# A change to a kernel

A Trainium2 kernel in Tile. Each change is traced through the code before it is run; then its result is given, and at the end why.

## The inputs

The reference program's inputs, by name, type and shape:

~~~text
L0_attn_x: float32 [2, 1024, 128]
L0_attn_Wq: float32 [128, 128]
L0_attn_Wk: float32 [128, 128]
L0_attn_Wv: float32 [128, 128]
L0_attn_Wo: float32 [128, 128]
L0_attn_W_down_kv: float32 [128, 32]
L0_attn_W_up_k: float32 [32, 128]
L0_attn_W_up_v: float32 [32, 128]
L0_ffn_router_w: float32 [160, 128]
L0_ffn_expert_bias: float32 [160]
L0_ffn_w_gate: float32 [160, 64, 128]
L0_ffn_w_down: float32 [160, 128, 64]
L0_ffn_w_gate_shared: float32 [64, 128]
L0_ffn_w_down_shared: float32 [128, 64]
L1_attn_M_init: float32 [128, 128]
L1_attn_eta_w: float32 [128]
L1_attn_eta_b: float32 [1]
L1_attn_alpha_w: float32 [128]
L1_attn_alpha_b: float32 [1]
L1_attn_gate_w: float32 [128]
L1_attn_gate_b: float32 [1]
L1_attn_vg_w1: float32 [128, 128]
L1_attn_vg_w2: float32 [128, 128]
L1_ffn_gate_w: float32 [8, 128]
L1_ffn_w13_weight: float32 [8, 512, 128]
L1_ffn_w2_weight: float32 [8, 128, 256]
~~~

## The kernel

This version passes the check below. Parts that the changes do not touch are left out, as marked.

~~~python
from contextlib import ExitStack
import concourse.bass as bass
import concourse.tile as tile
from concourse import mybir
from concourse.masks import make_identity
from concourse._compat import with_exitstack
F32 = mybir.dt.float32
I32 = mybir.dt.int32
BF16 = mybir.dt.bfloat16
AF = mybir.ActivationFunctionType
ALU = mybir.AluOpType
AX = mybir.AxisListType
PSUM = bass.MemoryType.PSUM
P = 128
B, S = 2, 1024
T = B * S
NT = T // P
NB = T // 512
NH, HD, DL = 16, 8, 32
NG = NH // 4
KT = S // P
CLAMP = 10000.0
DECAY = 0.01 * 0.01
SCALE = 1.0 / (128.0**0.5 + 1e-08)
NE, INTER0 = 160, 64
ROUTED_SCALE = 2.5
SENT = 12
SOME = 88
MORE = 128
PAGES = NE + MORE
FAR = -3.0e38
ONE = 32 * P * PAGES
ROUND = 1.5 * 2.0**23
CH = 64
NCH = S // CH
NE1, INTER1 = 8, 256
EPS = 1e-05
LIMIT = 2000.0
def attention_general(tc, small, xnT, wq_sb, wk_sb, wv_sb, wdn_sb, wuk_sb, wuv_sb, wo_sb,
                      ident, x_sb, ln_stats):
    nc = tc.nc
    with tc.tile_pool(name="gaw", bufs=1) as aw, tc.tile_pool(name="ga2", bufs=2) as a2, \
            tc.tile_pool(name="gps_s", bufs=2, space=PSUM) as ps_s, \
            tc.tile_pool(name="gps_t", bufs=2, space=PSUM) as ps_t, \
            tc.tile_pool(name="gps_o", bufs=1, space=PSUM) as ps_o, \
            tc.tile_pool(name="gps_m", bufs=1, space=PSUM) as ps_m:
        NF = 2 * S - P
        dec = aw.tile([P, NF], F32, tag="dec", name="dec")
# ... lines 49 to 52 left out
        for b in range(B):
            qT = aw.tile([P, NG, S], F32, tag="qT", name=f"qT_{b}")
            kT = aw.tile([P, NG, S], F32, tag="kT", name=f"kT_{b}")
            vv = aw.tile([P, KT, NG * P], F32, tag="vv", name=f"vv_{b}")
            for blk in range(2):
                cols = slice(b * S + blk * 512, b * S + (blk + 1) * 512)
                own = slice(blk * 512, (blk + 1) * 512)
                for g in range(NG):
                    pq = ps_t.tile([P, 512], F32, tag="t", name="pq")
                    nc.tensor.matmul(pq, wq_sb[:, g, :], xnT[:, cols], start=True, stop=True)
                    nc.scalar.mul(qT[:, g, own], pq, SCALE)
                pkv = ps_m.tile([P, 512], F32, tag="m", name="pkv")
                nc.tensor.matmul(pkv, wk_sb, xnT[:, cols], start=True, stop=False)
                nc.tensor.matmul(pkv, wv_sb, xnT[:, cols], start=False, stop=True)
                kvT = a2.tile([P, 512], F32, tag="kvT", name="kvT")
                nc.vector.tensor_copy(kvT, pkv)
                pl = ps_m.tile([DL, 512], F32, tag="m", name="pl")
                nc.tensor.matmul(pl, wdn_sb, kvT, start=True, stop=True)
                latT = a2.tile([DL, 512], F32, tag="latT", name="latT")
                nc.vector.tensor_copy(latT, pl)
                for g in range(NG):
                    pk = ps_t.tile([P, 512], F32, tag="t", name="pk")
                    nc.tensor.matmul(pk, wuk_sb[:, g, :], latT, start=True, stop=True)
                    nc.vector.tensor_copy(kT[:, g, own], pk)
                for i in range(4):
                    pv = ps_t.tile([P, 512], F32, tag="t", name="pv")
                    nc.tensor.matmul(pv, latT[:, i * P : (i + 1) * P], wuv_sb, start=True, stop=True)
                    nc.scalar.copy(vv[:, 4 * blk + i, :], pv)
            def scores(qt, h, rs):
                g, j = divmod(h, 4)
                rows = slice(32 * j, 32 * j + 32)
                sc = ps_s.tile([P, S], F32, tag="s", name="sc")
# ... lines 85 to 88 left out
                e = a2.tile([P, S], F32, tag="e", name="e", bufs=3)
                nc.vector.tensor_scalar(e, sc, -CLAMP, CLAMP, ALU.max, ALU.min)
                m = small.tile([P, 1], F32, tag="m", name="m")
# ... lines 92 to 94 left out
                nm = small.tile([P, 1], F32, tag="nm", name="nm")
# ... lines 96 to 98 left out
            def turned(e):
                et = a2.tile([P, KT, P], F32, tag="et", name="et", bufs=5)
                for c in range(2):
                    pt = ps_t.tile([P, 4, P], F32, tag="t", name="pt_e")
                    for i in range(4):
                        kt = 4 * c + i
                        nc.tensor.transpose(pt[:, i, :], e[:, kt * P : (kt + 1) * P], ident)
                    nc.scalar.copy(et[:, 4 * c : 4 * c + 4, :], pt)
                return et
            def values(g, o_ps, ets):
                for kt in range(KT):
                    for j in range(4):
                        c = (4 * g + j) * 32
                        nc.tensor.matmul(o_ps[32 * j : 32 * j + 32, g, :], vv[:, kt, c : c + 32],
                                         ets[j][:, kt, :], start=(kt == 0), stop=(kt == KT - 1))
            def projected(qt, o_ps, rs):
                t = b * KT + qt
                ri = small.tile([P, NH], F32, tag="ri", name="ri")
                nc.vector.reciprocal(ri, rs)
                rb = a2.tile([P, NH, 32], F32, tag="rb", name="rb", bufs=1)
                nc.gpsimd.tensor_copy(rb, ri.unsqueeze(2).to_broadcast([P, NH, 32]))
                pr = ps_m.tile([P, NG, P], F32, tag="m", name="pr")
                for g in range(NG):
                    nc.tensor.transpose(pr[:, g, :], rb[:, 4 * g : 4 * g + 4, :], ident)
                r_sb = a2.tile([P, NG, P], F32, tag="r_sb", name="r_sb", bufs=1)
                nc.scalar.copy(r_sb, pr)
                oT = a2.tile([P, NG, P], F32, tag="oT", name="oT")
                nc.vector.tensor_mul(oT, o_ps, r_sb)
                po = ps_m.tile([P, P], F32, tag="m", name="po")
# ... lines 128 to 135 left out
            for n in range(len(todo) + 1):
                if n < len(todo):
                    qt, h = todo[n]
                    if h == 0:
                        state[qt] = (ps_o.tile([P, NG, P], F32, tag="o", name="o_ps"),
                                     small.tile([P, NH], F32, tag="rs", name="rs"), [])
# ... lines 142 to 150 left out
def attention_bounded(tc, small, xnT, wq_sb, wkc, wvc, wo_sb, ident, x_sb, ln_stats,
                      up, dn, oh8, eps_t, route0, scattered):
    nc = tc.nc
    with tc.tile_pool(name="bw", bufs=1) as bw, tc.tile_pool(name="bk", bufs=1) as bk, \
            tc.tile_pool(name="bv", bufs=2) as bv, tc.tile_pool(name="bq", bufs=3) as bq, \
            tc.tile_pool(name="be", bufs=4) as be, tc.tile_pool(name="bo", bufs=2) as bo, \
            tc.tile_pool(name="ps_a", bufs=2, space=PSUM) as ps_a, \
            tc.tile_pool(name="ps_b", bufs=4, space=PSUM) as ps_b, tc.manual_schedule():
        def btile(shape, name):
            return bw.tile(shape, F32, tag=name, name=name)
# ... lines 161 to 165 left out
        vvs = [bv.tile([P, KT, NH + 1, 16], F32, tag="vv", name=f"vv{b}") for b in range(B)]
# ... lines 167 to 172 left out
        def pair(name):
            return ps_a.tile([P, 2, 512], F32, tag="a", name=name)
        def keys(b, g):
            kl[b, g] = bk.tile([P, S], F32, tag=f"kl{g}", name=f"kl{b}{g}")
            ku[b, g] = bk.tile([P, S], F32, tag=f"ku{g}", name=f"ku{b}{g}")
# ... lines 178 to 186 left out
            else:
                for blk in range(2):
                    own = slice(blk * 512, (blk + 1) * 512)
                    raw = bq.tile([P, 512], F32, tag="raw", name="kraw", bufs=2)
# ... lines 191 to 193 left out
        def values(b):
            pv = pair("pv")
            for i in range(KT):
                t = b * KT + i
                nc.tensor.matmul(pv[:, i // 4, (i % 4) * P : (i % 4 + 1) * P],
                                 xnT[:, t * P : (t + 1) * P], wvc, start=True, stop=True)
            for h in range(2):
                nc.scalar.copy(vvs[b][:, 4 * h : 4 * h + 4, 0:NH, 0:HD],
                               pv[:, h, :].rearrange("p (a h d) -> p a h d", a=4, d=HD))
        def second():
            own = x_sb[:, KT:NT, :]
            x1 = be.tile([P, KT, P], F32, tag="e", name="x1")
            nm, r, sq = [bq.tile([P, KT], F32, tag=f"s{n}", name=f"s{n}", bufs=1)
# ... lines 207 to 222 left out
            for blk in range(2):
                pt = ps_b.tile([P, 512], F32, tag="b", name="pt")
# ... lines 225 to 231 left out
        def queries(u):
            b, qb, g = units[u]
            own = slice(qb * 512, (qb + 1) * 512)
            pq = ps_b.tile([P, 512], F32, tag="b", name="pq")
            nc.tensor.matmul(pq, wq_sb[:, g, :], xnT[:, b * S + qb * 512 : b * S + (qb + 1) * 512],
                             start=True, stop=True)
            ql[u] = bq.tile([P, 512], F32, tag="ql", name="ql")
            qu[u] = bq.tile([P, 512], F32, tag="qu", name="qu")
            mp[u] = bq.tile([P, 4, 4, 2], F32, tag="mp", name="mp")
# ... lines 241 to 243 left out
            else:
                raw = bq.tile([P, 512], F32, tag="raw", name="qraw", bufs=2)
# ... lines 246 to 248 left out
        def shift(u):
            pm = ps_b.tile([P, 512], F32, tag="b", name="pm")
            for i in range(4):
                nc.tensor.transpose(pm[:, i * P : (i + 1) * P],
                                    pad[:, i, :, :].rearrange("p a b -> p (a b)"), ident)
            ms = bq.tile([P, 512], F32, tag="raw", name="ms", bufs=2)
            nc.scalar.copy(ms, pm)
            nc.gpsimd.tensor_add(qu[u], qu[u], ms)
            nc.gpsimd.tensor_add(ql[u], ql[u], ms)
        def largest(u, i, half):
# ... lines 259 to 262 left out
            if u == 0 and half:
                sa = [ps_b.tile([P, 512], F32, tag="b", name="sf") for _ in range(2)]
# ... lines 265 to 274 left out
            def after():
                if u == 0 and half:
                    for j in range(2):
                        nc.vector.tensor_reduce(mp[u][:, qt, 2 * half + j : 2 * half + j + 1, kb],
                                                sa[j], AX.X, ALU.max)
                else:
                    nc.vector.tensor_reduce(mp[u][:, qt, 2 * half : 2 * half + 2, kb], pa,
                                            AX.X, ALU.max)
            return todo, after
        def tile_of(u, k):
            return (4 * units[u][1] + k - FIRST) % KT
        FIRST = 4
        def rows_of(half, j):
            return slice(64 * half + 32 * j, 64 * half + 32 * j + 32)
        def other(u):
# ... lines 290 to 299 left out
            eo[u] = be.tile([P, 4, 512], F32, tag="eo", name="eo", bufs=1)
            for half in range(2):
                nc.scalar.activation(eo[u][:, 2 * half : 2 * half + 2, :], ps[half], AF.Exp)
        def exps(u, k, half):
            b, qb, g = units[u]
            kt = tile_of(u, k)
            if half == 1:
                es[u, k] = be.tile([P, 4, 512], F32, tag="e", name="e")
            e = es[u, k]
            ps = [ps_b.tile([P, 512], F32, tag="b", name="sb") for _ in range(2)]
# ... lines 310 to 317 left out
            def after():
                for j in range(2):
                    nc.scalar.activation(e[:, 2 * half + j, :], ps[j], AF.Exp)
            return todo, after
        def whole(u, k):
            cols = slice((k - FIRST) * P, (k - FIRST + 1) * P)
            nc.vector.copy_predicated(es[u, k][:, :, cols],
                                      upp.bitcast(I32).unsqueeze(1).to_broadcast([P, 4, P]),
                                      eo[u][:, :, cols])
        def both(*work):
            work = [w for w in work if w]
            for n in range(0, max((len(w[0]) for w in work), default=0), 2):
                for w in work:
                    for out, lhs, rhs in w[0][n : n + 2]:
                        nc.tensor.matmul(out, lhs, rhs, start=True, stop=True)
            for w in work:
                w[1]()
        def product(u, k):
# ... lines 336 to 338 left out
            o_ps = ps_b.tile([P, 512], F32, tag="b", name="o_ps")
# ... lines 340 to 344 left out
            if k == 1:
                od[u] = bo.tile([P, 512], F32, tag="od", name="od")
                nc.scalar.copy(od[u], o_ps)
            elif k == 2:
                os[u] = bo.tile([P, 512], F32, tag="o", name="o")
# ... lines 350 to 352 left out
            else:
                part = bo.tile([P, 512], F32, tag="part", name="part", bufs=1)
# ... lines 355 to 358 left out
        def sums(u):
            ps = ps_b.tile([P, 512], F32, tag="b", name="ps_r")[:, 0:16]
            for i in range(4):
                nc.tensor.matmul(ps[:, 4 * i : 4 * i + 4], os[u][:, i * P : (i + 1) * P],
                                 ident[:, HD::32], start=True, stop=True)
            ri = bo.tile([P, 16], F32, tag="ri", name="ri")
            nc.vector.reciprocal(ri, ps)
            ris[u] = bo.tile([P, 16, 32], F32, tag="rb", name="rb", bufs=1)
            nc.gpsimd.tensor_copy(ris[u], ri.unsqueeze(2).to_broadcast([P, 16, 32]))
        def divided(u):
            b, qb, g = units[u]
            pd = ps_b.tile([P, 512], F32, tag="b", name="pd")
            for i in range(4):
                nc.tensor.transpose(pd[:, i * P : (i + 1) * P],
                                    ris[u][:, 4 * i : 4 * i + 4, :].rearrange("p a b -> p (a b)"),
                                    ident)
            oT[g] = os[u]
            if g < NG - 1:
                oT[g] = bo.tile([P, 512], F32, tag=f"oT{g}", name=f"oT{g}", bufs=1)
            nc.vector.tensor_mul(oT[g], os[u], pd)
        def projected(u, po):
            b, qb, g = units[u]
            for i in range(4):
                for k in range(NG):
                    nc.tensor.matmul(po[:, i * P : (i + 1) * P], oT[k][:, i * P : (i + 1) * P],
                                     wo_sb[:, k, :], start=(k == 0), stop=(k == NG - 1))
            t = b * KT + 4 * qb
            nc.vector.tensor_add(x_sb[:, t : t + 4, :], x_sb[:, t : t + 4, :],
                                 po.rearrange("p (a b) -> p a b", a=4))
            for i in range(4):
                ln_stats(t + i)
        LEAD, N, U = 11, 9, len(units)
        when = [1, 2, 3, 4, 5, 6, 7, 8, 9, 10, 11, 12, 13, 14, 15, 16]
        routes = [route0(i, lambda name: ps_b.tile([P, 512], F32, tag="b", name=name))
# ... lines 393 to 398 left out
        for s in range(-LEAD, end + 4):
            v, i = divmod(s + LEAD, N)
            u, k = divmod(s, N)
            second = 0 <= s < end and k > 0
            first = v < U and k > 0
            i8 = i - (i > 2)
            if i == 0 and 1 <= v <= U:
                nc.vector.tensor_reduce(pad[:, :, :, HD], mp.pop(v - 1), AX.X, ALU.max, negate=True)
            both(exps(u, k, 1) if second else None, largest(v, i8, 0) if first else None)
            if 0 <= s - 2 < end and 0 <= (s - 2) % N - FIRST < 4:
                whole(*divmod(s - 2, N))
            if 0 <= s - 3 < end and (s - 3) % N:
                product(*divmod(s - 3, N))
            if k == 0 and 0 <= s < end:
                other(u)
            if i == 2 and v + 1 < U:
                queries(v + 1)
            both(exps(u, k, 0) if second else None, largest(v, i8, 1) if first else None)
            if i == 0 and 1 <= v <= U:
                shift(v - 1)
            if k == 5 and 1 <= u < U:
                sums(u - 1)
            if k == 8 and 1 <= u < U:
                divided(u - 1)
            if v == 0 and i != 3:
                next(others, None)
            if v == 0 and i in (3, 8):
                values(i // 8)
            if i == 4 and 0 <= v < NG - 1:
                keys(0, v + 1)
            if k == 4 and 5 <= u < 5 + NG:
                keys(1, u - 5)
            if i == 4 and u - 2 >= 0 and units[u - 2][2] == NG - 1:
                projected(u - 2, pair("po")[:, 0, :])
            for blk in range(NB - 1):
# ... lines 434 to 436 left out
            blk = (s - (N * 5 + 2 + when[-1] + 1)) // (4 * N)
            if 0 <= blk < NB and s < end:
                for g in sent[: blk + 1]:
                    if next(g, sent) is not sent:
                        break
        sums(U - 1)
# ... lines 443 to 448 left out
def model(ctx, tc, x, wq, wk, wv, wo, wdown, wupk, wupv, rw, ebias, wg, wd, wgs, wds,
          m0, etaalpha, eta_b, alpha_b, gw, gate_b, vg1, vg2, gw1, w13, w2, out):
    nc = tc.nc
    const = ctx.enter_context(tc.tile_pool(name="const", bufs=1))
    def cst(shape, name):
        return const.tile(shape, F32, tag=name, name=name)
    def load(ap, shape, name):
        w = cst(shape, name)
        nc.sync.dma_start(w, ap)
        return w
# ... lines 459 to 470 left out
    small = ctx.enter_context(tc.tile_pool(name="small", bufs=4))
    def ln_stats(t):
        st = small.tile([P, 6], F32, tag="st", name=f"st_{t}")
        nc.vector.bn_stats(st, x_sb[:, t, :])
        nc.vector.bn_aggr(mv[:, t, :], st)
    def ln_block(psum, xnT, blk, xn_of):
        pt = psum.tile([P, 4, P], F32, tag="m", name="pt")
        for i in range(4):
            t = 4 * blk + i
            xn = xn_of(t)
            nc.vector.tensor_scalar(xn, x_sb[:, t, :], mv[:, t, 0:1], rstd[:, t : t + 1],
                                    ALU.subtract, ALU.mult)
            nc.tensor.transpose(pt[:, i, :], xn, ident)
        nc.scalar.copy(xnT[:, blk * 512 : (blk + 1) * 512], pt.rearrange("p a b -> p (a b)"))
    fd = ctx.enter_context(tc.tile_pool(name="fd", bufs=1, space=bass.MemoryType.DRAM))
    xs = fd.tile([P * PAGES, P], F32, tag="xs", name="xs")
    ys = fd.tile([P * PAGES, P], F32, tag="ys", name="ys")
    wt = fd.tile([P * NE, P], F32, tag="wt", name="wt")
    l0w = ExitStack()
    rt = l0w.enter_context(tc.tile_pool(name="rt", bufs=1))
    def rtile(shape, name, dtype=F32):
        return rt.tile(shape, dtype, tag=name, name=name)
    U32 = mybir.dt.uint32
    tri = rtile([P, P], "tri", BF16)
    nc.gpsimd.memset(tri, float(PAGES))
    nc.gpsimd.affine_select(tri, tri, [[1, P]], ALU.is_ge, 0.0, base=-1, channel_multiplier=-1)
    nc.vector.scalar_tensor_tensor(tri, ident, float(ONE), tri, ALU.mult, ALU.add)
    consts = []
    for n, value in enumerate((1.0, float(PAGES), PAGES / P, 1.0 / P)):
        consts.append(rtile([P, P], f"const{n}", BF16))
        nc.gpsimd.memset(consts[n], value)
    ones_h, ahead, of_rows, of_cur = consts
    mid = rtile([P, 1], "mid")
    nc.gpsimd.memset(mid, float(P))
    one_e = rtile([P, NE], "one_e")
    nc.gpsimd.memset(one_e, 1.0)
    page = rtile([P, 1], "page")
    nc.gpsimd.iota(page, pattern=[[0, 1]], base=NE, channel_multiplier=1,
                   allow_small_or_imprecise_dtypes=True)
    floor_t = rtile([P, 1], "floor_t")
    nc.gpsimd.memset(floor_t, 1.0 / PAGES - 0.5 - 0.5 / (P * PAGES))
    rows = rtile([P, NE], "rows")
    nc.gpsimd.memset(rows, 0.0)
    cur = rtile([P, NE], "cur")
    nc.gpsimd.iota(cur, pattern=[[1, NE]], base=1, channel_multiplier=0,
                   allow_small_or_imprecise_dtypes=True)
    state = rtile([P, 2, NE], "state", BF16)
    nc.gpsimd.memset(state[:, 0, :], 0.0)
    nc.gpsimd.tensor_scalar(state[:, 1, :], cur, -float(P), None, ALU.add)
    given = rtile([P, 1], "given")
    nc.gpsimd.memset(given, float(NE))
    minus = rtile([P, 1], "minus")
    nc.gpsimd.memset(minus, -1.0)
    idx = rtile([P, NT, 8], "idxu", U32)
    ec = rtile([P, NB], "ec")
    xn_ = [rtile([P, 4, P], f"xn0{i}") for i in range(NB - 1)]
    pr_ = [rtile([P, 4, NE], f"pr{i}") for i in range(NB - 1)]
    key_ = [rtile([P, 4, NE], f"key{i}") for i in range(NB - 1)]
    m8_ = [rtile([P, 4, 8], f"m8{i}") for i in range(NB - 1)]
    m8s_ = [rtile([P, 4, 8], f"m8s{i}") for i in range(NB - 1)]
    x0T = rtile([P, 512], "x0T")
    mask = rtile([P, 4, NE], "mask")
    chosen = rtile([P, 4, NE], "chosen", BF16)
    crossed = rtile([P, 4, NE], "crossed")
    small_e = [rtile([P, NE], f"small_e{n}") for n in range(4)]
    small_t = [rtile([P, 4], f"small_t{n}") for n in range(4)]
    between = rtile([1, 1], "between")
    scatters = []
    def route0(i, psum):
        xn, pr, key, m8, m8s = xn_[i], pr_[i], key_[i], m8_[i], m8s_[i]
        t0 = 4 * i
        var, mean = mv[:, t0 : t0 + 4, 1], mv[:, t0 : t0 + 4, 0]
        q, y, a, nm = small_t
        nc.vector.tensor_scalar(q, var, EPS, None, ALU.add)
        nc.vector.tensor_scalar(y.bitcast(I32), q.bitcast(I32), -0.5, float(0x5F3759DF),
                                ALU.mult, ALU.add)
        nc.vector.tensor_scalar(q, q, -0.5, None, ALU.mult)
        for _ in range(3):
            nc.vector.tensor_mul(a, y, y)
            nc.vector.tensor_mul(a, a, q)
            nc.vector.scalar_tensor_tensor(y, a, 1.5, y, ALU.add, ALU.mult)
        nc.vector.scalar_tensor_tensor(nm, mean, -1.0, y, ALU.mult, ALU.mult)
        yield
        for j in range(4):
            nc.scalar.activation(xn[:, j, :], x_sb[:, t0 + j, :], AF.Identity,
                                 scale=y[:, j : j + 1], bias=nm[:, j : j + 1])
            if j == 1:
                yield
        yield
        pt = psum("pt_r")
        for j in range(4):
            nc.tensor.transpose(pt[:, j * P : (j + 1) * P], xn[:, j, :], ident)
        nc.scalar.copy(x0T, pt)
        yield
        for h in range(2):
            pl = psum("pl_f")[:, 0 : 2 * NE].rearrange("p (a e) -> p a e", a=2)
            for j in range(2):
                k = 2 * h + j
                nc.tensor.matmul(pl[:, j, :], x0T[:, k * P : (k + 1) * P], rw_sb,
                                 start=True, stop=True)
            nc.vector.tensor_add(pr[:, 2 * h : 2 * h + 2, :], pl,
                                 bias_sb.unsqueeze(1).to_broadcast([P, 2, NE]))
            yield
        (nc.gpsimd if i < NB - 1 else nc.vector).tensor_scalar(pr, pr, -80.0, None, ALU.max)
        yield
        nc.scalar.activation(pr, pr, AF.Exp, scale=-1.0)
        nc.scalar.activation(pr, pr, AF.Identity, scale=-1.0, bias=minus)
        yield
        for j in range(4):
            nc.vector.max(m8[:, j, :], pr[:, j, :])
            nc.vector.match_replace(mask[:, j, :], m8[:, j, :], pr[:, j, :], 0.0)
            if j == 1:
                yield
        nc.vector.tensor_scalar(chosen, mask, -0.5, None, ALU.is_ge)
        yield
        pn = psum("pn_r")[:, 0:NE]
        for j in range(4):
# ... lines 588 to 590 left out
        for h in range(2):
# ... lines 592 to 599 left out
            nc.scalar.activation(key[:, own, :], pv, AF.Identity, bias=mid)
            nc.scalar.activation(crossed[:, own, :], pv, AF.Identity, scale=1.0 / (P * PAGES),
                                 bias=floor_t)
            yield
# ... lines 604 to 609 left out
        nc.vector.scalar_tensor_tensor(far, e1, (P * PAGES - 1.0) * 32, more_e,
                                       ALU.add, ALU.subtract)
        nc.vector.tensor_scalar(crossed, crossed, ROUND, -ROUND, ALU.add, ALU.add)
        yield
        step = mask
        nc.vector.scalar_tensor_tensor(step, crossed, 1.0 - P * PAGES,
                                       far.unsqueeze(1).to_broadcast([P, 4, NE]),
                                       ALU.mult, ALU.add)
        nc.vector.scalar_tensor_tensor(step, crossed, 33.0, step, ALU.is_ge, ALU.mult)
        yield
        (nc.gpsimd if i < NB - 1 else nc.vector).tensor_add(key, key, step)
# ... lines 621 to 654 left out
    def scattered(i, first, end):
        for n in range(first, end):
            j, k = divmod(n, 8)
            nc.gpsimd.memset(between, 0.0)
            s = nc.gpsimd.indirect_dma_start(
                xs, bass.IndirectOffsetOnAxis(ap=idx[:, 4 * i + j, k : k + 1], axis=0),
                xn_[i][:, j, :], None).ins
            tc.declare_no_dep(s, group="rows", reason="no row is given out twice")
            tc.add_to_no_dep_group("rows", s)
            scatters.append(s)
            yield
    with tc.tile_pool(name="aw", bufs=1) as aw:
        def aload(ap, shape, name):
            w = aw.tile(shape, F32, tag=name, name=name)
            nc.sync.dma_start(w, ap)
            return w
# ... lines 671 to 697 left out
        ysr = ys.rearrange("(r n) d -> r n d", n=PAGES)
        for i in range(NE + SOME, PAGES, 8):
            nc.sync.dma_start(ysr[:, i : i + 8, :], zeros.unsqueeze(1).to_broadcast([P, 8, P]))
        wtr = wt.rearrange("(e p) c -> p e c", p=P)
# ... lines 702 to 709 left out
        xnT = aw.tile([P, T], F32, tag="xnT", name="xnT")
        wkc = aw.tile([P, NG, P], F32, tag="wkc", name="wkc")
        wvc = aw.tile([P, P], F32, tag="wvc", name="wvc")
        up = aw.tile([P, S], F32, tag="up", name="up")
        dn = aw.tile([P, S], F32, tag="dn", name="dn")
        oh8 = aw.tile([P, 1], F32, tag="oh8", name="oh8")
        with tc.tile_pool(name="a0", bufs=2) as a0, \
                tc.tile_pool(name="ps_0", bufs=2, space=PSUM) as ps_0, tc.manual_schedule():
            def once(shape, name, dtype=F32):
                return a0.tile(shape, dtype, tag=name, name=name, bufs=1)
# ... lines 720 to 732 left out
            pw = ps_0.tile([P, P], F32, tag="m", name="pw")
# ... lines 734 to 737 left out
            pw1 = ps_0.tile([DL, P], F32, tag="m", name="pw1")
# ... lines 739 to 741 left out
            def xn_of(t):
                return a0.tile([P, P], F32, tag="xn", name=f"xn_{t}", bufs=4)
            pwk = ps_0.tile([P, NG * P], F32, tag="w", name="pwk")
            nc.tensor.matmul(pwk, w1T, wuk_sb.rearrange("p a b -> p (a b)"), start=True, stop=True)
            pwv = ps_0.tile([P, P], F32, tag="w", name="pwv")
# ... lines 747 to 782 left out
            pn = ps_0.tile([P, 2 * NH], F32, tag="m", name="pn_w")
# ... lines 784 to 793 left out
            fl = aw.tile([1, 1], I32, tag="fl", name="fl")
# ... lines 795 to 802 left out
        with cond.Else():
            with tc.tile_pool(name="a1", bufs=2) as a1, \
                    tc.tile_pool(name="ps_1", bufs=2, space=PSUM) as ps_1:
# ... lines 806 to 809 left out
                for blk in (2, 3):
                    ln_block(ps_1, xnT, blk,
                             lambda t: a1.tile([P, P], F32, tag="xn", name=f"xn_{t}"))
            attention_general(tc, small, xnT, wq_sb, wk_sb, wv_sb, wdn_sb, wuk_sb, wuv_sb, wo_sb,
                              ident, x_sb, ln_stats)
            with tc.tile_pool(name="ps_r", bufs=4, space=PSUM) as ps_r:
                for i in range(NB - 1):
                    for _ in route0(i, lambda name: ps_r.tile([P, 512], F32, tag="r", name=name)):
# ... lines 818 to 820 left out
    with tc.tile_pool(name="fw", bufs=1) as fw, tc.tile_pool(name="fs", bufs=3) as fs, \
            tc.tile_pool(name="ps_g", bufs=4, space=PSUM) as ps_g, \
            tc.tile_pool(name="ps_o", bufs=1, space=PSUM) as ps_o, \
            tc.tile_pool(name="ps_s", bufs=3, space=PSUM) as ps_s:
        def ftile(shape, name):
            return fw.tile(shape, F32, tag=name, name=name)
        def side(shape, name):
            return ps_s.tile(shape, F32, tag="s", name=name)
        cD1 = fd.tile([KT, NE1 * B * P], F32, tag="cD1", name="cD1")
        l0b = ExitStack()
        l0p = l0b.enter_context(tc.tile_pool(name="l0p", bufs=1))
        wg_sb = l0p.tile([P, NE * INTER0], F32, tag="wg_sb", name="wg_sb")
        nq = NE * INTER0 // 4
        wdr = wd.rearrange("(n p) d -> p n d", p=P)
        wd_sb = l0p.tile([P, NE // 2, P], F32, tag="wd_sb", name="wd_sb")
        last_of = []
        for a, shape in ((xn_, [P, 4, P]), (pr_, [P, 4, NE]), (key_, [P, 4, NE]), (m8_, [P, 4, 8]),
                         (m8s_, [P, 4, 8])):
            a.append(ftile(shape, f"last{len(last_of)}"))
            last_of.append(a)
        sh_ = ExitStack()
        sh = sh_.enter_context(tc.tile_pool(name="sh", bufs=1))
        def shared(i):
            t0 = 4 * i
            pt = side([P, 4, P], "pt")
            for j in range(4):
                nc.tensor.transpose(pt[:, j, :], xn_[i][:, j, :], ident)
            xT = sh.tile([P, 512], F32, tag="xsh", name="xsh", bufs=3)
            nc.scalar.copy(xT, pt.rearrange("p a b -> p (a b)"))
            yield
            g_ps = ps_g.tile([INTER0, 512], F32, tag="g", name="gs_ps")
            nc.tensor.matmul(g_ps, wgs_sb, xT, start=True, stop=True)
            hh = sh.tile([INTER0, 512], F32, tag="hsh", name="hsh", bufs=1)
            nc.scalar.activation(hh, g_ps, AF.Silu)
            po = side([P, 4, P], "po_s")
            for j in range(4):
                nc.tensor.matmul(po[:, j, :], hh[:, j * P : (j + 1) * P], wds_sb,
                                 start=True, stop=True)
            nc.vector.tensor_add(x_sb[:, t0 : t0 + 4, :], x_sb[:, t0 : t0 + 4, :], po)
            yield
        widx = fw.tile([P, MORE], U32, tag="widx", name="widx")
        count = fw.tile([1, 1], I32, tag="count", name="count")
        erow = fw.tile([1, MORE], I32, tag="erow", name="erow")
        def further():
            e1 = fs.tile([P, 1], F32, tag="e1", name="e1")
            left = fs.tile([P, NB], F32, tag="left", name="left")
            nc.vector.scalar_tensor_tensor(left, ec, NE - 0.5, ec, ALU.is_lt, ALU.mult,
                                           accum_out=e1)
            eb = fs.tile([P, P], F32, tag="eb", name="eb", bufs=1)
            nc.vector.tensor_copy(eb, e1.to_broadcast([P, P]))
            pe = side([P, P], "pe_r")
            nc.tensor.matmul(pe, eb, ident, start=True, stop=True)
            nc.vector.tensor_scalar(erow, pe[0:1, :], float(P), None, ALU.mult)
            nc.vector.tensor_scalar(widx, pe, float(P), prow, ALU.mult, ALU.add)
            nc.vector.tensor_scalar(count, given[0:1, :], -float(NE), None, ALU.add)
        xsr = xs.rearrange("(r n) d -> r n d", n=PAGES)
        GP = 8
        xg, hg, wx_g = {}, {}, {}
        def fetched(n):
            xp = p3.tile([P, GP, P], F32, tag="xp", name="xp")
            ld = nc.sync.dma_start(xp, xsr[:, n * GP : (n + 1) * GP, :]).ins
            for s in scatters:
                tc.add_manual_dep(ld, s.name, mybir.DependencyInfo(mybir.DependencyClass.Sync,
                                                                   mybir.DependencyReason.DATA),
                                  reason="rows of the page")
            xg[n] = xp
            if n * GP >= NE and n not in wx_g:
                wx = p3.tile([P, GP, P], F32, tag="wx", name="wx", bufs=2)
                for q in range(GP):
                    c = n * GP + q - NE
                    nc.gpsimd.indirect_dma_start(
                        wx[:, q, :], None, wt,
                        bass.IndirectOffsetOnAxis(ap=widx[:, c : c + 1], axis=0))
                wx_g[n] = wx
        def by_sp(groups):
            for i, n in enumerate(groups):
                while i > 1 and groups[i - 2] in wx_g:
                    yield
                wx_g[n] = l0p.tile([P, GP, P], F32, tag="wx_s", name="wx_s", bufs=2)
                for q in range(GP):
                    c = n * GP + q - NE
                    at = nc.sync.value_load(erow[0:1, c : c + 1], min_val=0, max_val=(NE - 1) * P)
                    nc.sync.dma_start(wx_g[n][:, q, :], wt[bass.ds(at, P), :])
                    yield
        def turned(n):
            xp = xg[n]
            xT = p2.tile([P, GP, P], F32, tag="xT", name="xT")
            for h in range(2):
                pt = side([P, 4, P], "pt_x")
                for q in range(4):
                    nc.tensor.transpose(pt[:, q, :], xp[:, 4 * h + q, :], ident)
                if h:
                    nc.vector.tensor_copy(xT[:, 4:8, :], pt)
                else:
                    nc.scalar.copy(xT[:, 0:4, :], pt)
            xg[n] = xT
        def opened(n):
            xT = xg.pop(n)
            if n in wx_g:
                hg[n] = p2.tile([P, GP, P], F32, tag="hx", name="hx")
                g_ps = ps_g.tile([P, GP // 2, P], F32, tag="g", name="gx_ps")
                for q in range(GP):
                    half = slice(64 * (q % 2), 64 * (q % 2) + 64)
                    nc.tensor.matmul(g_ps[half, q // 2, :], wx_g[n][:, q, 0:INTER0], xT[:, q, :],
                                     start=True, stop=True)
                both = hg[n].rearrange("p (a b) d -> p a b d", b=2)
                for s in range(2):
                    for to in range(2):
                        nc.scalar.activation(both[64 * to : 64 * to + 64, :, s, :],
                                             g_ps[64 * s : 64 * s + 64], AF.Silu)
                return
            g_ps = ps_g.tile([P, GP // 2, P], F32, tag="g", name="g_ps")
            for m in range(GP // 2):
                for s in range(2):
                    e = n * GP + 2 * m + s
                    nc.tensor.matmul(g_ps[64 * s : 64 * s + 64, m, :],
                                     wg_sb[:, e * INTER0 : (e + 1) * INTER0],
                                     xT[:, 2 * m + s, :], start=True, stop=True)
            hg[n] = p2.tile([P, GP // 2, P], F32, tag="hg", name="hg")
            nc.scalar.activation(hg[n], g_ps, AF.Silu)
        def closed(n):
            h = hg.pop(n)
            y = p2.tile([P, GP, P], F32, tag="y", name="y", bufs=3)
            y_ps = [ps_g.tile([P, 512], F32, tag="g", name="y_ps") for _ in range(2)]
            wx = wx_g.pop(n, None)
            parts_ = {}
            for s in range(2):
                half = slice(64 * s, 64 * s + 64)
                if wx is None:
                    yv = y_ps[s].rearrange("p (a b) -> p a b", b=P)
                    todo = [(yv[:, m, :], h[half, m, :], wd_sb[half, n * GP // 2 + m, :])
                            for m in range(GP // 2)]
                    to = y.rearrange("p (a b) d -> p a b d", b=2)[:, :, s, :]
                else:
                    yv = y_ps[s].rearrange("p (a b) -> p a b", b=INTER0)
                    todo = [(yv[:, q, :], h[half, q, :], wx[half, q, INTER0:P]) for q in range(GP)]
                    to = y[:, :, 64 * s : 64 * s + 64]
                parts_[s] = yv, todo, to
            for pair in zip(parts_[0][1], parts_[1][1]):
                for o, lhs, rhs in pair:
                    nc.tensor.matmul(o, lhs, rhs, start=True, stop=True)
            nc.scalar.copy(parts_[0][2], parts_[0][0])
            nc.vector.tensor_copy(parts_[1][2], parts_[1][0])
            nc.sync.dma_start(ysr[:, n * GP : (n + 1) * GP, :], y)
        def pages(groups, beside, loads):
            for n in range(-2, len(groups) + 2):
                for ahead, step in ((2, fetched), (0, turned), (-1, opened), (-2, closed)):
                    if 0 <= n + ahead < len(groups):
                        step(groups[n + ahead])
                for _ in range(4):
                    next(beside, None)
                for _ in range(2):
                    next(loads, None)
        hmb = ftile([P, 2, P], "hmb")
        nc.scalar.copy(hmb, hm.unsqueeze(2).to_broadcast([P, 2, P]))
        idle = ftile([1, 1], "idle")
        outr = out.rearrange("(n p) d -> p n d", p=P)
        def of_pair(a, p):
            return a.rearrange("p (b k) c -> p b k c", b=B)[:, :, p, :]
        def roots(p):
            rt = fs.tile([P, 2, B], F32, tag="rt", name="rt")
            nc.scalar.activation(rt[:, 0, :], of_pair(mv, p)[:, :, 1], AF.Sqrt, bias=eps_t)
            nc.scalar.activation(rt[:, 1, :], of_pair(mv, p)[:, :, 1], AF.Sqrt, scale=float(P))
            return rt
        def normal(p, rt, name):
            r = fs.tile([P, B], F32, tag="rp", name="rp")
            nc.vector.reciprocal(r, rt[:, 0, :])
            nm = fs.tile([P, B], F32, tag="nmr", name="nmr")
            nc.vector.scalar_tensor_tensor(nm, of_pair(mv, p)[:, :, 0], -1.0, r, ALU.mult, ALU.mult)
            xn = f2.tile([P, B, P], F32, tag=name, name=name)
            for b in range(B):
                nc.scalar.activation(xn[:, b, :], x_sb[:, b * KT + p, :], AF.Identity,
                                     scale=r[:, b : b + 1], bias=nm[:, b : b + 1])
            return xn, r
        def turned_pair(xn, name):
            pt = side([P, B, P], "pt")
            for b in range(B):
                nc.tensor.transpose(pt[:, b, :], xn[:, b, :], ident)
            xT = f2.tile([P, B, P], F32, tag=name, name=name, bufs=3)
            nc.scalar.copy(xT, pt)
            return xT
        ready, made, x1T, x2T, xcs = {}, {}, {}, {}, {}
        def prepared(p):
            rt = roots(p)
            yield
            xn, r = normal(p, rt, "xn1")
            yield
            xnT = x1T[p] = turned_pair(xn, "x1T")
            kn = fs.tile([P, B], F32, tag="kn", name="kn")
            nc.vector.tensor_mul(kn, rt[:, 1, :], r)
            nc.vector.tensor_scalar(kn, kn, EPS, None, ALU.max)
            kw = kws[p % 2]
            nc.vector.reciprocal(kn, kn)
            nc.vector.tensor_mul(kw[:, :, 0:2], h1.unsqueeze(1).to_broadcast([P, B, 2]),
                                 kn.unsqueeze(2).to_broadcast([P, B, 2]))
            yield
            pz = side([P, B, 2], "pz")
            for b in range(B):
                nc.tensor.matmul(pz[:, b, :], xnT[:, b, :], ea_sb, start=True, stop=True)
            sg = fs.tile([P, B, 2], F32, tag="sg", name="sg")
            for n in range(2):
                nc.scalar.activation(sg[:, :, n], pz[:, :, n], AF.Tanh, scale=0.5,
                                     bias=half_b[:, n : n + 1])
            pk = side([P, B, 4], "pk_m")
            for b in range(B):
                nc.tensor.matmul(pk[:, b, :], xn[:, b, :], kw[:, b, :], start=True, stop=True)
            km = fs.tile([P, B, 2], F32, tag="km", name="km")
            nc.vector.tensor_copy(km, pk[:, :, 0:2])
            dm = fs.tile([P, B, 2], F32, tag="dm", name="dm")
# ... lines 1030 to 1034 left out
            gate = fs.tile([P, B, 2], F32, tag="gate", name="gate")
# ... lines 1036 to 1041 left out
            am = fs.tile([P, B, 2], F32, tag="am", name="am")
            bk = fs.tile([P, B, 2], F32, tag="bk", name="bk")
# ... lines 1044 to 1050 left out
        def memory(p):
            xnT = x1T.pop(p)
            outT = f2.tile([P, B, P], F32, tag="outT", name="outT")
            siT = f2.tile([P, B, P], F32, tag="siT", name="siT")
            made[p] = outT, siT
            for c in range(2):
                last = p == KT - 1 and c == 1
                own = slice(c * CH, (c + 1) * CH)
                pa = side([P, B, CH], "pa")
# ... lines 1060 to 1065 left out
                hs = fs.tile([P, B], F32, tag="hs", name="hs")
# ... lines 1067 to 1074 left out
                for b in range(B):
                    kept.append(f2.tile([P, P], F32, tag=f"kp{b}", name="kp"))
# ... lines 1077 to 1083 left out
                ss = fs.tile([P, B], F32, tag="ss", name="ss")
                news = []
                for b in range(B):
                    new = f2.tile([P, P], F32, tag=f"new{b}", name="new")
                    nc.vector.scalar_tensor_tensor(new, pe[:, b, :], bk[:, b, c : c + 1], kept[b],
                                                   ALU.mult, ALU.add)
                    sq = f2.tile([P, P], F32, tag="sq", name="sq_n")
# ... lines 1091 to 1095 left out
                nr = fs.tile([P, B], F32, tag="nr", name="nr")
# ... lines 1097 to 1103 left out
        def finished(p):
# ... lines 1105 to 1124 left out
            l8 = fs.tile([P, B, NE1], F32, tag="l8", name="l8")
            chosen = fs.tile([P, B, NE1], F32, tag="chosen", name="chosen")
            both = fs.tile([P, B], F32, tag="both", name="both")
# ... lines 1128 to 1130 left out
            pr = fs.tile([P, B, NE1], F32, tag="pr1", name="pr_g")
# ... lines 1132 to 1144 left out
            cT = f2.tile([NE1, B * P], F32, tag="cT2", name="cT2")
            nc.scalar.mul(cT, pc.rearrange("p a b -> p (a b)"), 0.5)
            nc.sync.dma_start(cD1[p].rearrange("(e t) -> e t", e=NE1), cT)
            cs = f2.tile([P, NE1, B * P], F32, tag="cb1", name="cb1")
# ... lines 1149 to 1151 left out
        def experts1(p):
            cs, xT = xcs.pop(p), x2T.pop(p).rearrange("p a b -> p (a b)")
            o_ps = ps_o.tile([P, 512], F32, tag="o", name="og_ps")[:, : B * P]
            xc, hw = {}, {}
            def weighted(e):
                xc[e] = f3.tile([P, B * P], F32, tag="xc", name="xc")
                nc.vector.tensor_mul(xc[e], xT, cs[:, e, :])
            def product(ps, e, part, rhs):
                for h in range(2):
                    at = (4 * e + 2 * part + h) * P
                    nc.tensor.matmul(ps[:, h, :], w13_sb[:, at : at + P], rhs, start=True, stop=True)
            def closed(e):
                for h in range(2):
                    nc.tensor.matmul(o_ps, w2_sb[:, 2 * e + h, :], hw[e][:, h, :],
                                     start=(e == h == 0), stop=(e == NE1 - 1 and h == 1))
            weighted(0)
            weighted(1)
            for e in range(NE1):
                g_ps = ps_g.tile([P, 2, B * P], F32, tag="g", name="gg_ps")
                product(g_ps, e, 0, xT)
                hh = f3.tile([P, 2, B * P], F32, tag="hh", name="hh_g")
                nc.scalar.activation(hh, g_ps, AF.Silu)
                yield
                u_ps = ps_g.tile([P, 2, B * P], F32, tag="g", name="u_ps")
# ... lines 1176 to 1178 left out
                hw[e] = f3.tile([P, 2, B * P], F32, tag="hw", name="hw_g")
# ... lines 1180 to 1184 left out
            o_sb = f2.tile([P, B, P], F32, tag="o_sb", name="o_sb")
# ... lines 1186 to 1188 left out
            for b in range(B):
                nc.tensor.transpose(pt[:, b, :], o_sb[:, b, :], ident)
            xb = of_pair(x_sb, p)
            nc.vector.tensor_add(xb, xb, pt)
            for b in range(B):
                nc.sync.dma_start(outr[:, b * KT + p, :], x_sb[:, b * KT + p, :])
            yield
        def gathered():
            late = []
            def add(t, k, gt):
                nc.vector.scalar_tensor_tensor(x_sb[:, t, :], gt, w8[:, t, k : k + 1],
                                               x_sb[:, t, :], ALU.mult, ALU.add)
                if k == 7:
                    ln_stats(t)
            for p in range(KT):
                for t in (p, KT + p):
                    for k in range(8):
                        gt = f3.tile([P, P], F32, tag="gt", name="gt", bufs=24)
                        nc.gpsimd.indirect_dma_start(
                            gt, None, ys, bass.IndirectOffsetOnAxis(ap=idx[:, t, k : k + 1], axis=0))
                        late.append((t, k, gt))
                        if len(late) > 16:
                            add(*late.pop(0))
                            yield
            for a in late:
                add(*a)
                yield
        def steps(g, n=1):
            for _ in range(n):
                next(g, None)
        w = weights()
        with tc.manual_schedule():
            last = route0(NB - 1, lambda name: ps_g.tile([P, 512], F32, tag="g", name=name))
            behind = scattered(NB - 2, SENT, 32)
            beside = [shared(i) for i in range(NB)]
            steps(last)
            nc.vector.memset(wg_sb[0:1, 0:1], 0.0)
            for i in range(4):
                nc.sync.dma_start(wg_sb[:, i * nq : (i + 1) * nq], wg[:, i * nq : (i + 1) * nq])
                nc.sync.dma_start(wd_sb[:, 20 * i : 20 * i + 20, :], wdr[:, 20 * i : 20 * i + 20, :])
            steps(behind, 32)
            steps(beside[0])
            steps(last, 3)
            steps(last, 2)
            steps(last, 2)
            steps(beside[1])
            steps(last, 2)
            for _ in last:
                pass
            for _ in scattered(NB - 1, 0, 32):
                pass
            further()
            loads = by_sp(range(NE // GP, (NE + SOME) // GP - 1, 2))
            for i in range(NB):
                for _ in beside[i]:
                    pass
        sh_.close()
        some = (NE + SOME) // GP
        more = nc.values_load(count[0:1, 0:1], min_val=0, max_val=MORE,
                              skip_runtime_bounds_check_because="full pages of 8 T rows")
        with tc.tile_pool(name="p2", bufs=2) as p2, tc.tile_pool(name="p3", bufs=3) as p3:
            with tc.manual_schedule():
                first, own = list(range(NE // GP, some)), list(range(NE // GP))
                mixed, own = own[:2], own[2:]
                for n in range(len(first)):
                    mixed += first[n : n + 1] + own[: 1 + n % 2]
                    own = own[1 + n % 2 :]
                pages(mixed + own, w, loads)
                for _ in w:
                    pass
            with tc.If(more > SOME):
                pages(list(range(some, PAGES // GP)), iter(()), iter(()))
        l0b.close()
        layer1 = ExitStack()
        f1 = layer1.enter_context(tc.tile_pool(name="f1", bufs=1))
        f2 = layer1.enter_context(tc.tile_pool(name="f2", bufs=2))
        f3 = layer1.enter_context(tc.tile_pool(name="f3", bufs=3))
        w13_sb = f1.tile([P, NE1 * 2 * INTER1], F32, tag="w13_sb", name="w13_sb")
        w2_sb = f1.tile([P, NE1 * 2, P], F32, tag="w2_sb", name="w2_sb")
        with tc.manual_schedule():
            sums = gathered()
            steps(sums)
            steps(sums, 15)
            for w, a in ((w13_sb[0:1, 0:1], (w13_sb, w13)),
                         (w2_sb[0:1, 0, 0:1], (w2_sb, w2.rearrange("(n p) d -> p n d", p=P)))):
                nc.gpsimd.memset(w, 0.0)
                nc.sync.dma_start(*a)
            nxt, main = prepared(0), memory(0)
            steps(nxt, 3)
            steps(main)
            steps(sums, 2)
            steps(main)
            steps(nxt)
            steps(sums, 2)
            steps(nxt)
            for _ in range(2):
                steps(main)
                steps(sums, 2)
            nxt, after, opened = prepared(1), [finished(0)], []
            steps(main)
            steps(sums, 2)
            steps(main)
            steps(after[0], 2)
            steps(sums, 2)
            steps(main)
# ... lines 1294 to 1303 left out
            for s in range(1, KT + 2):
                main = memory(s) if s < KT else iter(())
                nxt = prepared(s + 1) if s + 1 < KT else iter(())
                for j in range(NE1):
                    if j == (3 if s == 1 else 5) and s - 1 < KT:
                        opened.append(experts1(s - 1))
                    if j == 3:
# ... lines 1311 to 1324 left out
                    if j % 4 != 3:
                        steps(main)
                        if j == 6 and s < KT:
                            after = [finished(s)]
                        for f in after:
                            steps(f)
                    if j > 3:
                        steps(nxt)
                    steps(sums, 4 if s == 1 and j < 3 else 2)
                    if opened:
                        steps(opened[-1])
                    if len(opened) > 1 and j == 6:
                        opened.pop(0)
            while opened:
                for _ in opened.pop(0):
                    pass
# ... lines 1341 to 1343 left out
    def heads(w):
        n = w.shape[0]
        padded = np.zeros((n, NH, 32), w.dtype)
        padded[:, :, :HD] = w.reshape(n, NH, HD)
        return padded.reshape(n, NG, P)
# ... lines 1349 to 1376 left out
def kernel(**inputs):
# ... lines 1378 to 1382 left out
    for name, a in _laid_out(np, {k: np.asarray(v) for k, v in inputs.items()}).items():
        a = np.ascontiguousarray(a)
        arrays[f"in_{name}"] = a
        args.append(nc.dram_tensor(f"in_{name}", a.shape, mybir.dt.from_np(a.dtype),
                                   kind="ExternalInput").ap())
    args.append(nc.dram_tensor("out_x", (T, P), F32, kind="ExternalOutput").ap())
# ... lines 1389 to 1393 left out
~~~

## The check

Each version is built for the chip and then run in the instruction-level simulator with its race detector on. The run must end, and the outputs must be finite and agree with the reference within bounds. A version can fail by a data race, a semaphore race, a deadlock, NaN or inf, wrong values, a read of memory that it has not written, or a refusal by the build. The simulator fills memory that was never written with NaN and refuses most reads of bytes that still belong to an earlier tile. Tile gives a tile its slot at its first write; tiles of one tag take their slots in the order in which the code first writes them, while other ready work may be reordered; a deadlock over slots is found when the kernel is built.

## Change 1, to the kernel above

~~~diff
--- before.py
+++ after.py
@@ -884,8 +884,8 @@
                                                                    mybir.DependencyReason.DATA),
                                   reason="rows of the page")
             xg[n] = xp
-            if n * GP >= NE and n not in wx_g:
-                wx = p3.tile([P, GP, P], F32, tag="wx", name="wx", bufs=2)
+            if n * GP >= NE + SOME:
+                wx = p3.tile([P, GP, P], F32, tag="wx", name="wx", bufs=1)
                 for q in range(GP):
                     c = n * GP + q - NE
                     nc.gpsimd.indirect_dma_start(
@@ -894,9 +894,9 @@
                 wx_g[n] = wx
         def by_sp(groups):
             for i, n in enumerate(groups):
-                while i > 1 and groups[i - 2] in wx_g:
+                while i > 2 and groups[i - 3] in wx_g:
                     yield
-                wx_g[n] = l0p.tile([P, GP, P], F32, tag="wx_s", name="wx_s", bufs=2)
+                wx_g[n] = l0p.tile([P, GP, P], F32, tag="wx_s", name="wx_s", bufs=3)
                 for q in range(GP):
                     c = n * GP + q - NE
                     at = nc.sync.value_load(erow[0:1, c : c + 1], min_val=0, max_val=(NE - 1) * P)
@@ -969,7 +969,7 @@
                         step(groups[n + ahead])
                 for _ in range(4):
                     next(beside, None)
-                for _ in range(2):
+                for _ in range(3):
                     next(loads, None)
         hmb = ftile([P, 2, P], "hmb")
         nc.scalar.copy(hmb, hm.unsqueeze(2).to_broadcast([P, 2, P]))
@@ -1238,7 +1238,7 @@
             for _ in scattered(NB - 1, 0, 32):
                 pass
             further()
-            loads = by_sp(range(NE // GP, (NE + SOME) // GP - 1, 2))
+            loads = by_sp(range(NE // GP, (NE + SOME) // GP))
             for i in range(NB):
                 for _ in beside[i]:
                     pass
~~~

### Trace

1. The diff by hunk.
   - `fetched`: the condition becomes `n * GP >= NE + SOME`; tag `wx` in `p3` goes from `bufs=2` to `bufs=1`.
   - `by_sp`: the guard becomes `i > 2` with `groups[i - 3]`; tag `wx_s` in `l0p` goes from 2 to 3 slots.
   - `pages`: `next(loads, None)` runs three times per trip, not two.
   - `loads`: `range(20, 30, 2)` becomes `range(20, 31)`, eleven groups 20 to 30.

2. Does every group find its weights? `some` is 248 // 8 = 31 and `PAGES // GP` is 36. The new condition holds for n >= 31. Groups 20 to 30 come only from `by_sp`, groups 31 to 35 only from `fetched`, and 0 to 19 use `wg_sb`. The partition has no gap. Whether `by_sp` has recorded `wx_g[n]` before `opened(n)` depends on the pace.

3. The list `mixed + own` is 0, 1, 20, 2, 21, 3, 4, 22, 5, 23, 6, 7, 24, 8, 25, 9, 10, 26, 11, 27, 12, 13, 28, 14, 29, 15, 16, 30, 17, 18, 19. Groups 20 to 30 sit at positions 2, 4, 7, 9, 12, 14, 17, 19, 22, 24, 27. `opened` runs at trip position + 1, `closed` at position + 2. Before trip n, 3(n + 2) calls of `loads` have been made. Each group takes 8 calls.
   - Group 20: calls 1 to 8; opened at trip 3, after 15 calls.
   - Group 21: calls 9 to 16; opened at trip 5, after 21.
   - Group 22: calls 17 to 24; opened at trip 8, after 30.
   - Group 25: calls 41 to 48; opened at trip 15, after 51.
   - Group 29: calls 73 to 80; opened at trip 25, after 81.
   - Group 30: calls 81 to 88; opened at trip 28, after 90.
   Groups 23, 24, 26, 27 and 28 end at calls 32, 40, 56, 64, 72 against 36, 45, 60, 66, 75. All loads precede their reads.

4. Does the guard lose a call? Group 23 starts at call 25, in trip 6; group 20 was popped in trip 4. Group 26 starts at call 49, in trip 14; group 23 was popped in trip 11. Group 29 starts at call 73, in trip 22; group 26 was popped in trip 19. Group 30 starts at call 81, in trip 24; group 27 was popped in trip 21. The others have similar room: 24 starts in trip 8 after 21 went in trip 6, and 28 in trip 19 after 25 went in trip 16. Three `wx_s` slots therefore rotate with every old reader already issued.

5. Indices: c = n * GP + q - NE reaches 87 for group 30, inside `erow` of 128. `at` is at most 159 * 128, and `wt` has 160 * 128 rows. The operands and the DMA queue are of the kind already used.

6. Space: a slot of either tag is 8 * 128 * 4 = 4096 bytes per partition. `l0p` gains one and `p3` loses one while both live. Before `p3` opens, `sh` holds three `xsh` and one `hsh`, 8192 bytes; it closes before `p2` and `p3`, whose tiles take far more. The peak does not grow from this.

7. The single `wx` slot in the conditional block: `pages(list(range(some, PAGES // GP)), ...)` has groups 31, 32, 33, 34, 35.
   - Trip -2: `fetched(31)` writes wx31.
   - Trip -1: `fetched(32)` writes wx32.
   - Trip 0: `fetched(33)`, `turned(31)`.
   - Trip 1: `fetched(34)`, `turned(32)`, `opened(31)`.
   - Trip 2: `fetched(35)`, `turned(33)`, `opened(32)`, `closed(31)`.
   The last readers of wx31 are the matmuls of `closed(31)`, on `wx[half, q, INTER0:P]`. With one slot, the first write of wx32 needs those matmuls done.

8. Can reordering save it, since this call stands outside `tc.manual_schedule()`? `opened(32)` could be passed by ready work. But `closed(31)` writes `y_ps`, of tag `g` in `ps_g`, and `opened(32)` writes `gx_ps`, of the same tag. The code's order in tag `g` is gx31, gx32, then the two `y_ps` of 31. First writes within a tag keep that order, so `y_ps` of 31 follows the first write of gx32. That write is a matmul reading `wx_g[32][:, q, 0:INTER0]`, which needs wx32 loaded. The four PSUM slots do not alter the order of first writes.

9. The cycle: wx32's load needs wx31 released; that needs `closed(31)`; its `y_ps` needs gx32 first written; that needs wx32. With two slots wx33 was the first to wait, for `closed(31)` in trip 2, while `opened(33)` is in trip 3, so no cycle existed. The `If` condition at run time does not matter, because slots are assigned at build.

10. Forecast: the paced loads close with one call to spare at group 29, and space closes. The slot cycle of step 9 holds on every schedule and should be met while the kernel is built, as a deadlock. The left-out parts of `weights` do not enter the cycle.

Verdict before the run: it deadlocks (chance of passing: 4 in 100).

### Result

The version deadlocked.

~~~text
DeadlockException: Deadlock detected!
Tile wx_18283 (needed by I-18286, InstDMACopy from kernel.py::891) is waiting for a slot of tag 'wx' (without tag= or offset=, a tile's tag is its name) of pool 'p3' (bufs=1); all of that tag's slots are held by wx_18256.
Tile xT_18478 (needed by I-18490, InstTensorCopy from kernel.py::913) is waiting for a slot of tag 'xT' (without tag= or offset=, a tile's tag is its name) of pool 'p2' (bufs=2); all of that tag's slots are held by xT_18375, xT_18429.
Tile pt_x_18534 (needed by I-18535, InstMatmult from kernel.py::911) is waiting for a slot of tag 's' of pool 'ps_s' (bufs=3); all of that tag's slots are held by pt_x_18479, pt_x_18485, pt_x_18528.
If the tiles on a line above must be live at the same time, raise bufs= for their tag or give some of them another tag.
  line 1389, in kernel: with tile.TileContext(nc) as tc:
~~~

## Trying a fix

Step 9 found this fault: `wx_18283` is group 32's tile, needed at line 891, and `wx_18256` is group 31's, holding the only slot. The `xT` and `pt_x` lines are backlog behind it. The conditional groups need more slots; `wx_s` already has three, idle by then.

~~~diff
--- before.py
+++ after.py
@@ -886,5 +886,5 @@
             xg[n] = xp
             if n * GP >= NE + SOME:
-                wx = p3.tile([P, GP, P], F32, tag="wx", name="wx", bufs=1)
+                wx = l0p.tile([P, GP, P], F32, tag="wx_s", name="wx_s", bufs=3)
                 for q in range(GP):
                     c = n * GP + q - NE
~~~

Groups 31, 32 and 33 get separate slots; group 34 waits for `closed(31)`, which comes before `opened(34)` and needs only group 32 opened first. `l0p` stays open past the conditional block, and no `wx` remains in `p3`, so 4096 bytes per partition are saved rather than added. The remaining risk is a fault hidden in the paced loads, such as the 88 register loads on the sync queue, or in slots passing from those loads into the conditional block. Chance of passing: 86 in 100.

The patched version passed the check.

The pass confirms that three `wx_s` slots remove the slot cycle, with the eleven paced groups kept; the patched version was not run on a chip. It cures the fault. It gives up the separate `wx` slots, so the first conditional loads wait for readers of the paced tiles. `bufs=2` on `wx` in `p3` would take 4096 more bytes per partition than the failing version.

## Why change 1 failed

The deciding rule, from the check's statement, is that tiles of one tag are first written in code order. It keeps `closed(31)` behind `gx_ps` of group 32, although the block stands outside `tc.manual_schedule()`. Before the change, tag `wx` had two slots, so group 32 could load while group 31 was still in use.

On a chip. The build stops while the instructions are being ordered, so no program exists and nothing reaches a chip.

The trace in hindsight. Steps 7 to 9 decided it and hold: the one `wx` slot, `opened(32)` written before `closed(31)`, and the order within tag `g`. The message confirms the wait on `wx`; it does not name the link through `g`, which follows from the order rule.

The recount agrees for steps 3 and 4. Group 29 ends at call 80 and is opened after 81, group 30 ends at 88 against 90, and group 29 starts in trip 22, after group 26 went in trip 19.

The patched version keeps three `wx_s` slots, three `loads` calls per trip and all eleven groups in `by_sp`, so its pass bears out steps 3 to 5 in the simulator. It fetches groups 31 to 35 into `l0p`, which keeps the split of step 2. Its pass alone does not settle step 6: the patched version has three such slots in all, where the failing version had four.

To carry over. When a change lowers `bufs` of a tag in a software-pipelined loop, count how many tiles of it are live between the first use and the last, and check whether the last reader of the old tile is ordered, for example through another tag's first writes, behind a reader of the new one.
